# A change to a kernel

A Trainium2 kernel in raw Bass. Each change is traced through the code before it is run; then its result is given, and at the end why.

## The inputs

From the reference program:

~~~python
kernel_name = 'mk_flamingo_gated_d1_seqx_r8_5c7a4e'
~~~

The reference program's inputs, by name, type and shape:

~~~text
x: float32 [4, 256, 256]
ctx_512: float32 [4, 256, 64]
g_xattn: float32 [1]
g_ffn: float32 [1]
L0_xattn_Wq: float32 [64, 64]
L0_xattn_Wk: float32 [64, 64]
L0_xattn_gamma_raw: float32 []
L0_ffn_gate_w: float32 [8, 256]
L0_ffn_w_gate: float32 [8, 256, 176]
L0_ffn_w_up: float32 [8, 256, 176]
L0_ffn_w_down: float32 [8, 176, 256]
L0_ffn_sw_gate: float32 [256, 704]
L0_ffn_sw_up: float32 [256, 704]
L0_ffn_sw_down: float32 [704, 256]
L0_ffn_shared_gate_w: float32 [256, 1]
~~~

## The kernel

This version passes the check below. Parts that the changes do not touch are left out, as marked.

~~~python
from contextlib import ExitStack
import concourse.bass as bass
from concourse import mybir
ALU = mybir.AluOpType
ACT = mybir.ActivationFunctionType
F32 = mybir.dt.float32
F32R = mybir.dt.float32r
U32 = mybir.dt.uint32
P = 128
NB, NTOK, D, DC = 4, 256, 256, 64
KD = D // P
E, EI, SI = 8, 176, 704
MOE_CH = E * EI // P
CHUNKS = (E * EI + SI) // P
SH_CH = CHUNKS - MOE_CH
TAIL = E * EI + SI - CHUNKS * P
SLOTS = CHUNKS // 2 + 1
TOPK = int(NTOK * 0.3)
ROUNDS = (TOPK + 7) // 8
EPS = 1e-5
CW = 10
TOPK_DONE = [1, 2, 4, 6, 8, ROUNDS]
C_SLOT = SH_CH // 2 + 1
C_SLOTS = SLOTS - C_SLOT
BIG = 3.0e38
assert SH_CH == 5 and CHUNKS == 16 and TAIL == 64 and NTOK == 2 * P
PIECE = 1024
PIECES = [("gu", (0, 1)), ("gu", (2, 3)), ("wd", (0, 1, 2, 3)), ("gu", (4, CHUNKS)),
          ("gu", (5, 6)), ("gu", (7, 8)), ("wd", (4, 5, 6, 7)), ("gu", (9, 10)), ("gu", (11, 12)),
          ("wd", (8, 9, 10, 11)), ("gu", (13, 14)), ("wd", (12, 13, 14, 15)), ("gu", (15,))]
C_IOTA, C_HALF, C_SCAL, C_GW = P, P + 8, P + 9, P + 12
CONST = C_GW + KD * CW
WCOLS = PIECE * (len(PIECES) - 1) + 512
RING = 5
DOWN_PAD, END_PAD, H_PAD = 112, 16, 120
EARLY = 6
QUIET = 4
WARM_LOAD, WARM_CTX, WARM_QK, WARM_SIM, WARM_ROUND, WARM_STATS, WARM_Y = 6, 5, 2, 2, 2, 6, 1
GU = [n for n, (what, _) in enumerate(PIECES) if what == "gu"]
WD = [n for n, (what, _) in enumerate(PIECES) if what == "wd"]
DOWN_AT = PIECE * (len(GU) - 1) + 512 + DOWN_PAD
W_SB = DOWN_AT + PIECE * len(WD) + END_PAD
def sb_column(n):
    return PIECE * GU.index(n) if n in GU else DOWN_AT + PIECE * WD.index(n)
def place(kind, chunk):
    for n, (what, chunks) in enumerate(PIECES):
        if what == kind and chunk in chunks:
            return n, sb_column(n) + chunks.index(chunk) * (512 if kind == "gu" else 256)
def gu_at(chunk):
    return place("gu", chunk)
def wd_at(chunk):
    if chunk == CHUNKS:
        n, col = gu_at(CHUNKS)
        return n, col + 256
    return place("wd", chunk)
def chunks_of(m):
    if m < SH_CH // 2:
        return 2 * m, 2 * m + 1
    if m < C_SLOT:
        return SH_CH - 1, CHUNKS
    return tuple(c for c in (2 * m - 1, 2 * m) if c < CHUNKS)
def pieces_in(m):
    two = C_SLOT - 1
    if m < two:
        return [EARLY + m]
    if m == two:
        return [EARLY + m, EARLY + m + 1]
    return [n for n in (EARLY + m + 1,) if n < len(PIECES)]
def columns(m):
    return NTOK * len(chunks_of(m))
def build(nc, x, qk_in, const, wpack, out):
    x_v = x.rearrange("b (r p) d -> p (b r) d", p=P)
    out_v = out.rearrange("b (r p) d -> p (b r) d", p=P)
    NSLOT = NB * SLOTS
    with ExitStack() as ctx:
        def sb(name, shape, dt=F32):
            return ctx.enter_context(nc.sbuf_tensor(name, shape, dt))
        def sem(name):
            return ctx.enter_context(nc.semaphore(name))
        def bank(name):
            return ctx.enter_context(nc.psum_tensor(name, [P, 512], F32))
        gate_ps = [bank("gate0"), bank("gate1")]
        up_ps = [bank("up0"), bank("up1")]
        sim_ps = bank("sim_ps")
        down_ps = [bank("down0"), bank("down1")]
        misc_ps = bank("misc")
        th_ps = sim_ps
        xs = sb("xs", [P, 2 * NB, D])
        qk_sb = sb("qk_sb", [P, 2 * DC + NB * NTOK])
        w_qk = qk_sb[:, 0:2 * DC]
        ctxT = qk_sb[:, 2 * DC:]
        qT = sb("qT", [P, NB * NTOK])
        kT = sb("kT", [P, NB * NTOK])
        const_sb = sb("const_sb", [P, CONST])
        ident = const_sb[:, 0:P]
        iota8 = const_sb[:, C_IOTA:C_IOTA + 8]
        minus_half = const_sb[:, C_HALF:C_HALF + 1]
        scal_sb = const_sb[:, C_SCAL:C_SCAL + 3]
        gw_raw = const_sb[:, C_GW:C_GW + KD * CW]
        ones = nc.const_aps.tensor(1.0, (P, 512), mybir.dt.bfloat16)
        tscal = sb("tscal", [P, 3])
        coef = sb("coef", [P, 4])
        c_res, c_adj, c_ffn = coef[:, 1:2], coef[:, 2:3], tscal[:, 1:2]
        gw = sb("gw", [P, KD, 2 * CW], F32R)
        shared_w = sb("shared_w", [P, NB, 2])
        raw = sb("raw", [P, RING, PIECE])
        w_hi = sb("w_hi", [P, W_SB], F32R)
        w_lo = sb("w_lo", [P, W_SB], F32R)
        sim = sb("sim", [P, NB - 1, 2, NTOK])
        work = sb("work", [P, 2, NTOK])
        top8 = sb("top8", [P, 2, 8])
        th1 = sb("th1", [P, 2, NTOK])
        adj = sb("adj", [P, 2, NTOK])
        base0 = sb("base0", [P, 2, D])
        st1 = sb("st1", [P, 2, 6])
        mv1 = sb("mv1", [P, NB, 2, 2])
        ln1 = sb("ln1", [P, NB, 4, 2])
        st2 = sb("st2", [P, 2, 6])
        mv2 = sb("mv2", [P, 2, 2])
        rs2 = sb("rs2", [P, 2, 2])
        y = sb("y", [P, 2, D])
        yT_hi = sb("yT_hi", [P, NB, 2 * NTOK], F32R)
        yT_lo = sb("yT_lo", [P, NB, 2 * NTOK], F32R)
        lg = sb("lg", [P, 2, CW])
        lmax = sb("lmax", [P, 2, 8])
        lidx = sb("lidx", [P, 2, 8], U32)
        lidf = sb("lidf", [P, 2, 2])
        dz = sb("dz", [P, 2, 2])
        tdz = sb("tdz", [P, 2, 2])
        wts = sb("wts", [P, 2, 3])
        pick = sb("pick", [P, 2, 2, E])
        comb = sb("comb", [P, 2, E])
        cT = sb("cT", [E, NTOK])
        c_sb = sb("c_sb", [P, 2, NTOK])
        act_in = sb("act_in", [P, 1])
        act_out = sb("act_out", [P, 1])
        sb("h_pad", [P, H_PAD])
        silu_sb = sb("silu_sb", [P, 2, 512])
        h32 = sb("h32", [P, 2, 512])
        h_hi = sb("h_hi", [P, 3, 512], F32R)
        h_lo = sb("h_lo", [P, 3, 512], F32R)
        st0 = sb("st0", [P, 2, 6])
        pair = sb("pair", [P, 2, 2, 2])
        qk0_in, ctx_in, const_in = (sem(n) for n in ("qk0_in", "ctx_in", "const_in"))
        c_in = sem("c_in")
        x_in = [sem(f"x_in{b}") for b in range(NB)]
        raw_in = [sem(f"raw_in{s}") for s in range(RING)]
        out_sent = sem("out_sent")
        qk_ready, sim_ready, adjT_ready, yT_ready, logit_ready, cT_ready = (sem(n) for n in (
            "qk_ready", "sim_ready", "adjT_ready", "yT_ready", "logit_ready", "cT_ready"))
        gu_ready, down_done = sem("gu_ready"), sem("down_done")
        tscal_done, q_copied, sim_copied, tanh_done, th1_done, base_done = (sem(n) for n in (
            "tscal_done", "q_copied", "sim_copied", "tanh_done", "th1_done", "base_done"))
        yhi_done, tdz_done, cT_copied, silu_done, hhi_done, whi_done = (sem(n) for n in (
            "yhi_done", "tdz_done", "cT_copied", "silu_done", "hhi_done", "whi_done"))
        zeroed, xstat_step, mv1_done, topk_step, adj_done, x2a_done, x2_done = (sem(n) for n in (
            "zeroed", "xstat_step", "mv1_done", "topk_step", "adj_done", "x2a_done", "x2_done"))
        stat2_step, mv2_done, y_done, ylo_done, route_step, dz_done, comb_done = (sem(n) for n in (
            "stat2_step", "mv2_done", "y_done", "ylo_done", "route_step", "dz_done", "comb_done"))
        t2_done, hid_done, shared_added, out_done, k_copied, shared_done = (sem(n) for n in (
            "t2_done", "hid_done", "shared_added", "out_done", "k_copied", "shared_done"))
        first_rows_done = sem("first_rows_done")
        first_stat, pair_step = sem("first_stat"), sem("pair_step")
        rest_zeroed = sem("rest_zeroed")
        lg_copied, tail_lo_done = sem("lg_copied"), sem("tail_lo_done")
        x2_ready, x2_copied, var_ready = sem("x2_ready"), sem("x2_copied"), sem("var_ready")
        gw_split, coef_step, ln1_step, ln1_done = (sem(n) for n in (
            "gw_split", "coef_step", "ln1_step", "ln1_done"))
        rs2_step, rs2_done, wlo_done, hlo_done = (sem(n) for n in (
            "rs2_step", "rs2_done", "wlo_done", "hlo_done"))
        def later_sim_bank(b):
            return {1: sim_ps, 2: down_ps[0], 3: up_ps[1]}[b]
        def sim_bank(b, r):
            if b == 0:
                return (misc_ps, down_ps[1])[r][:, 0:NTOK]
            return later_sim_bank(b)[:, r * NTOK:(r + 1) * NTOK]
        def th1_of(b, r):
            return th1[:, r, :] if b == 0 else th_ps[:, r * NTOK:(r + 1) * NTOK]
        def x2_of_first(r):
            return (gate_ps[1], sim_ps)[r][:, 0:D]
        def yT_of_first(r, k):
            if r == 0:
                return misc_ps[:, k * P:(k + 1) * P]
            return down_ps[k][:, 0:P]
        def y_parts(tile, r):
            return tile[:, 0, :].rearrange("p (k r n) -> p k r n", k=KD, r=2)[:, :, r, :]
        def high_of_y(b, k):
            return 2 + k if b == 0 else b + 3
        def low_of_y(b):
            return b + 3
        def qk_bank(b):
            return (gate_ps[0], gate_ps[1], up_ps[0])[b - 1]
        def first_qk(h):
            return up_ps[1 - h][:, 0:P]
        def low_made(eng, s):
            eng.wait_ge(hlo_done, s + 1)
            if s % SLOTS == C_SLOT - 1:
                eng.wait_ge(tail_lo_done, s // SLOTS + 1)
        def expert_rows(g, r):
            if g < NB - 1:
                return down_ps[0][:, r * D:(r + 1) * D]
            return (down_ps[0], sim_ps)[r][:, 0:D]
        def shared_rows(r):
            return down_ps[1][:, r * D:(r + 1) * D]
        block = ctx.enter_context(nc.Block())
        @block.sync
        def _(sp):
            def spread_c(b):
                sp.wait_ge(cT_copied, b + 1)
                if b >= 2:
                    sp.wait_ge(hid_done, C_SLOTS * (b - 1))
                sp.dma_start(c_sb[:, b % 2, :], cT[:, None, :].to_broadcast([E, P // E, NTOK])).then_inc(c_in, 16)
            first = 2 * DC + NTOK
            sp.dma_start(qk_sb[0:DC, 0:first], qk_in[:, 0:first]).then_inc(qk0_in, 16)
            sp.dma_start(xs[:, 0:2, :], x_v[:, 0:2, :]).then_inc(x_in[0], 16)
            for n in range(len(PIECES)):
                if n == len(PIECES) - 1:
                    spread_c(0)
                if n >= RING:
                    sp.wait_ge(wlo_done, n - RING + 1)
                w = min(PIECE, WCOLS - n * PIECE)
                sp.dma_start(raw[:, n % RING, 0:w], wpack[:, n * PIECE:n * PIECE + w]).then_inc(raw_in[n % RING], 16)
                if n == 0:
                    sp.dma_start(qk_sb[0:DC, first:], qk_in[:, first:]).then_inc(ctx_in, 16)
                if 1 <= n < NB:
                    b = n
                    sp.dma_start(xs[:, 2 * b:2 * b + 2, :], x_v[:, 2 * b:2 * b + 2, :]).then_inc(x_in[b], 16)
            for b in range(NB):
                if b + 1 < NB:
                    spread_c(b + 1)
                for i in (2 * b, 2 * b + 1):
                    sp.wait_ge(out_done, i + 1)
                    sp.dma_start(out_v[:, i, :], xs[:, i, :]).then_inc(out_sent, 16)
            sp.wait_ge(out_sent, 16 * 2 * NB)
        @block.tensor
        def _(pe):
            def query_key(b, ps):
                pe.matmul(ps[:, 0:NTOK], w_qk[0:DC, :], ctxT[0:DC, b * NTOK:(b + 1) * NTOK],
                          start=True, stop=True).then_inc(qk_ready, 1)
            def first_query_key():
                pe.wait_ge(rest_zeroed, 3)
                for h in range(2):
                    pe.matmul(first_qk(h), w_qk, ctxT[:, h * P:(h + 1) * P], start=True, stop=True).then_inc(qk_ready, 1)
            def first_similarity():
                def scores(r, h):
                    return pe.matmul(sim_bank(0, r)[:, h * P:(h + 1) * P], qT[:, r * P:(r + 1) * P],
                                     kT[:, h * P:(h + 1) * P], start=True, stop=True)
                for h in range(2):
                    pe.wait_ge(q_copied, h + 1)
                    pe.wait_ge(k_copied, h + 1)
                    if h == 0:
                        scores(0, 0)
                scores(0, 1).then_inc(sim_ready, 1)
                scores(1, 0)
                scores(1, 1).then_inc(sim_ready, 1)
            def similarity(b):
                pe.wait_ge(q_copied, b + 2)
                pe.wait_ge(k_copied, b + 2)
                for r in range(2):
                    i = 2 * b + r
                    pe.matmul(sim_bank(b, r), qT[0:DC, i * P:(i + 1) * P], kT[0:DC, b * NTOK:(b + 1) * NTOK],
                              start=True, stop=True).then_inc(sim_ready, 1)
            def first_base():
                pe.wait_ge(const_in, 16)
                pe.wait_ge(base_done, 2)
                pe.wait_ge(sim_copied, 1)
                for r in range(2):
                    pe.matmul(x2_of_first(r), ident, base0[:, r, :], start=True, stop=False, skip_group_check=True)
            def first_x2():
                pe.wait_ge(sim_copied, NB - 1)
                def turned(c, r):
                    return pe.matmul(x2_of_first(r)[:, c * P:(c + 1) * P], adj[:, c, r * P:(r + 1) * P], ident,
                                     start=False, stop=(c == 1), skip_group_check=True)
                def straight(r):
                    return pe.matmul(x2_of_first(r), ident, adj[:, r, :], start=False, stop=False, skip_group_check=True)
                pe.wait_ge(adj_done, 1)
                straight(0)
                turned(0, 0)
                pe.wait_ge(adj_done, 2)
                turned(1, 0).then_inc(x2_ready, 1)
                turned(0, 1)
                straight(1)
                turned(1, 1).then_inc(x2_ready, 1)
            def first_transpose_y():
                pe.wait_ge(y_done, 1)
                for k in range(KD):
                    last = pe.transpose(yT_of_first(0, k), y[:, 0, k * P:(k + 1) * P], ident)
                last.then_inc(yT_ready, 1)
                keep_warm(WARM_Y)
                for k in range(KD):
                    pe.wait_ge(y_done, 2 + k)
                    pe.transpose(yT_of_first(1, k), y[:, 1, k * P:(k + 1) * P], ident).then_inc(yT_ready, 1)
            def transpose_adj(b):
                for c in range(2):
                    pe.wait_ge(adj_done, 2 * b + c + 1)
                    for r in range(2):
                        last = pe.transpose(misc_ps[:, r * NTOK + c * P:r * NTOK + (c + 1) * P],
                                            adj[:, c, r * P:(r + 1) * P], ident)
                last.then_inc(adjT_ready, 1)
            def transpose_y(b):
                for r in range(2):
                    pe.wait_ge(y_done, 2 * b + r + 2)
                    for k in range(KD):
                        half = pe.transpose(misc_ps[:, k * NTOK + r * P:k * NTOK + (r + 1) * P],
                                            y[:, r, k * P:(k + 1) * P], ident)
                        if r == 1:
                            half.then_inc(yT_ready, 1)
            def logits(b):
                pe.wait_ge(yhi_done, high_of_y(b, 1))
                pe.wait_ge(ylo_done, low_of_y(b))
                pe.wait_ge(gw_split, 2)
                for r in range(2):
                    for k in range(KD):
                        at = slice(k * NTOK + r * P, k * NTOK + (r + 1) * P)
                        base = r * 2 * CW
                        pe.matmul(misc_ps[:, base:base + 2 * CW], yT_hi[:, b, at], gw[:, k, :],
                                  start=(k == 0), stop=False, skip_group_check=True)
                        last = pe.matmul(misc_ps[:, base:base + CW], yT_lo[:, b, at], gw[:, k, 0:CW],
                                         start=False, stop=(k == KD - 1), skip_group_check=True)
                last.then_inc(logit_ready, 1)
            def transpose_comb(b):
                pe.wait_ge(comb_done, b + 1)
                for r in range(2):
                    last = pe.transpose(misc_ps[0:E, r * P:(r + 1) * P], comb[:, r, :], ident)
                last.then_inc(cT_ready, 1)
            def gate_up(s, between=None):
                g, m = s // SLOTS, s % SLOTS
                if s == 1:
                    pe.wait_ge(x2_copied, 2)
                if s >= 2:
                    pe.wait_ge(silu_done, s - 1)
                    pe.wait_ge(t2_done, s - 1)
                    if (s - 2) % SLOTS == C_SLOT - 1:
                        pe.wait_ge(tail_lo_done, g + 1)
                for q, c in enumerate(chunks_of(m)):
                    n, col = gu_at(c)
                    if g == 0:
                        pe.wait_ge(whi_done, n + 1)
                        pe.wait_ge(wlo_done, n + 1)
                    banks = (gate_ps, up_ps) if c < CHUNKS else (gate_ps,)
                    for y_part, parts in ((yT_hi, (w_hi, w_lo)), (yT_lo, (w_hi,))):
                        both = [(half, k) for half in range(len(banks)) for k in range(KD)]
                        if s == 0 and q == 0:
                            both = [(half, k) for k in range(KD) for half in range(len(banks))]
                        for half, k in both:
                            if m == 0 and q == 0 and half == 0:
                                pe.wait_ge(*((yhi_done, high_of_y(g, k)) if y_part is yT_hi else (ylo_done, low_of_y(g))))
                            wk = slice(col + (half * KD + k) * P, col + (half * KD + k + 1) * P)
                            for w in parts:
                                last = pe.matmul(banks[half][s % 2][:, q * NTOK:(q + 1) * NTOK], w[:, wk],
                                                 y_part[:, g, k * NTOK:(k + 1) * NTOK],
                                                 start=(y_part is yT_hi and k == 0 and w is w_hi),
                                                 stop=(y_part is yT_lo and k == KD - 1))
                    if q == 0 and between is not None:
                        between()
                last.then_inc(gu_ready, 1)
            def down(s):
                g, m = s // SLOTS, s % SLOTS
                pe.wait_ge(hhi_done, s + 1)
                if m == 0 and g >= 1:
                    pe.wait_ge(shared_added, 2 * g)
                if m == C_SLOT and g >= 1:
                    pe.wait_ge(out_done, 2 * g)
                chunks = chunks_of(m)
                if g == 0:
                    for c in chunks:
                        pe.wait_ge(whi_done, wd_at(c)[0] + 1)
                        pe.wait_ge(wlo_done, wd_at(c)[0] + 1)
                def rows_of_sum(r):
                    return expert_rows(g, r) if m >= C_SLOT else shared_rows(r)
                def rows(q, r):
                    return slice(q * NTOK + r * P, q * NTOK + (r + 1) * P)
                def high_times_both(q, r):
                    at = wd_at(chunks[q])[1]
                    new_bank = r == 0 or (m == C_SLOT and g == NB - 1)
                    pe.matmul(rows_of_sum(r), h_hi[:, s % 3, rows(q, r)], w_hi[:, at:at + D],
                              start=m in (0, C_SLOT) and q == 0 and new_bank, stop=False, skip_group_check=True)
                    return pe.matmul(rows_of_sum(r), h_hi[:, s % 3, rows(q, r)], w_lo[:, at:at + D],
                                     start=False, stop=chunks[q] == CHUNKS, skip_group_check=True)
                def low_times_high(q, r):
                    at = wd_at(chunks[q])[1]
                    return pe.matmul(rows_of_sum(r), h_lo[:, s % 3, rows(q, r)], w_hi[:, at:at + D],
                                     start=False, stop=m == SLOTS - 1, skip_group_check=True)
                if s == NSLOT - 1:
                    high_times_both(0, 0)
                    low_made(pe, s)
                    low_times_high(0, 0).then_inc(first_rows_done, 1)
                    high_times_both(0, 1)
                    low_times_high(0, 1).then_inc(down_done, 1)
                    return
                low = [q for q, c in enumerate(chunks) if c < CHUNKS]
                for q in low:
                    for r in range(2):
                        high_times_both(q, r)
                low_made(pe, s)
                for q in low:
                    for r in range(2):
                        last = low_times_high(q, r)
                if CHUNKS in chunks:
                    for r in range(2):
                        last = high_times_both(1, r)
                last.then_inc(down_done, 1)
            def keep_warm(n, ps=gate_ps[0]):
                for _ in range(n):
                    pe.matmul(ps[:, :], ones[:, 0:P], ones, start=True, stop=True)
            keep_warm(WARM_LOAD)
            pe.wait_ge(qk0_in, 16)
            first_query_key()
            first_similarity()
            keep_warm(WARM_CTX, up_ps[1])
            pe.wait_ge(ctx_in, 16)
            for b in range(1, NB):
                query_key(b, qk_bank(b))
                keep_warm(WARM_QK, up_ps[1])
            for b in range(1, NB):
                similarity(b)
                keep_warm(WARM_SIM)
            first_base()
            for half_round in range(2 * (ROUNDS - 3), 2 * (ROUNDS - 1) + 1):
                pe.wait_ge(topk_step, 2 * half_round)
                keep_warm(WARM_ROUND)
            first_x2()
            keep_warm(WARM_STATS)
            first_transpose_y()
            for s in range(NSLOT):
                g, m = s // SLOTS, s % SLOTS
                gate_up(s, between={0: lambda: logits(g), 2: lambda: transpose_comb(g)}.get(m))
                if m == 8 and g + 1 < NB:
                    transpose_y(g + 1)
                if s >= 2:
                    down(s - 2)
                if m == 6 and g + 1 < NB:
                    pe.wait_ge(cT_copied, g + 1)
                    transpose_adj(g + 1)
            down(NSLOT - 2)
            down(NSLOT - 1)
        @block.scalar
        def _(act):
            def weights_hi(n):
                w = min(PIECE, WCOLS - n * PIECE)
                act.wait_ge(raw_in[n % RING], 16 * (n // RING + 1))
                act.activation(w_hi[:, sb_column(n):sb_column(n) + w], raw[:, n % RING, 0:w], ACT.Copy).then_inc(whi_done, 1)
            def copy_q(b):
                act.wait_ge(qk_ready, b + 2)
                act.activation(qT[0:DC, b * NTOK:(b + 1) * NTOK], qk_bank(b)[0:DC, 0:NTOK], ACT.Copy).then_inc(q_copied, 1)
            def first_copy_q():
                for h in range(2):
                    act.wait_ge(qk_ready, h + 1)
                    act.activation(qT[0:DC, h * P:(h + 1) * P], first_qk(h)[0:DC, :], ACT.Copy).then_inc(q_copied, 1)
            def copy_k(b):
                act.activation(kT[0:DC, b * NTOK:(b + 1) * NTOK], qk_bank(b)[DC:2 * DC, 0:NTOK], ACT.Copy).then_inc(k_copied, 1)
            def copy_sim(b):
                act.wait_ge(sim_ready, 2 * b + 2)
                act.activation(sim[:, b - 1, :, :], later_sim_bank(b)[:, :], ACT.Copy).then_inc(sim_copied, 1)
            def tanh_sim(b):
                if b == 0:
                    for r in range(2):
                        act.wait_ge(topk_step, 3 + r)
                        act.activation(th1[:, r, :], sim_bank(0, r), ACT.Tanh, scale=1.0 / 32).then_inc(tanh_done, 1)
                    act.wait_ge(tanh_done, 2)
                    act.wait_ge(coef_step, 4)
                    act.activation(th1[:, :, :], th1[:, :, :], ACT.Identity, bias=c_adj, scale=c_adj).then_inc(th1_done, 1)
                    return
                act.wait_ge(sim_copied, b)
                if b == 1:
                    act.wait_ge(x2_copied, 2)
                if b >= 2:
                    act.wait_ge(x2a_done, b - 1)
                act.activation(th_ps[:, :], sim[:, b - 1, :, :], ACT.Tanh, scale=1.0 / 32).then_inc(tanh_done, 1)
                act.wait_ge(tanh_done, b + 2)
                act.activation(th_ps[:, :], th_ps[:, :], ACT.Identity, bias=c_adj, scale=c_adj).then_inc(th1_done, 1)
            def residual_base(b):
                act.wait_ge(ln1_done, b + 1)
                if b >= 1:
                    act.wait_ge(adj_done, 2 * (b + 1))
                for r in range(2):
                    base = base0[:, r, :] if b == 0 else th_ps[:, r * D:(r + 1) * D]
                    act.activation(base, xs[:, 2 * b + r, :], ACT.Identity,
                                   bias=ln1[:, b, 3, r:r + 1], scale=ln1[:, b, 2, r:r + 1]).then_inc(base_done, 1)
            def first_split_y():
                def keep_x2(r):
                    act.wait_ge(y_done, 1 + KD * r)
                    act.activation(xs[:, r, :], x2_of_first(r), ACT.Copy).then_inc(x2_copied, 1)
                keep_x2(0)
                act.wait_ge(yT_ready, 1)
                act.activation(y_parts(yT_hi, 0), misc_ps[:, 0:KD * P].rearrange("p (k n) -> p k n", k=KD),
                               ACT.Copy).then_inc(yhi_done, 1)
                for k in range(KD):
                    act.wait_ge(yT_ready, 2 + k)
                    act.activation(y_parts(yT_hi, 1)[:, k, :], yT_of_first(1, k), ACT.Copy).then_inc(yhi_done, 1)
                keep_x2(1)
            def split_y(b):
                act.wait_ge(yT_ready, KD * (b + 1) + 1)
                act.activation(yT_hi[:, b, :], misc_ps[:, :], ACT.Copy).then_inc(yhi_done, 1)
            def copy_cT(b):
                act.wait_ge(cT_ready, b + 1)
                if b >= 1:
                    act.wait_ge(c_in, 16 * b)
                act.activation(cT[:, :], misc_ps[0:E, 0:NTOK], ACT.Copy).then_inc(cT_copied, 1)
            def silu(s):
                m = s % SLOTS
                cols = columns(m)
                act.wait_ge(gu_ready, s + 1)
# ... lines 504 to 513 left out
            def hidden_hi(s):
                act.wait_ge(t2_done, s + 1)
                if s >= 3:
                    act.wait_ge(down_done, s - 2)
                cols = columns(s % SLOTS)
                if s % SLOTS == C_SLOT - 1:
                    rows = slice(P - TAIL, P)
                    act.activation(h_hi[:, s % 3, 0:NTOK], h32[:, s % 2, 0:NTOK], ACT.Copy)
                    act.activation(h_hi[rows, s % 3, NTOK:], gate_ps[s % 2][rows, NTOK:], ACT.Copy).then_inc(hhi_done, 1)
                else:
                    act.activation(h_hi[:, s % 3, 0:cols], h32[:, s % 2, 0:cols], ACT.Copy).then_inc(hhi_done, 1)
# ... lines 525 to 565 left out
        def _(dve):
            def stats(tile, st, mv, step, done, count):
                for r in range(2):
                    dve.bn_stats(st[:, r, :], tile[:, r, :]).then_inc(step, 1)
                for r in range(2):
                    dve.wait_ge(step, 2 * count + r + 1)
                    dve.bn_aggr(mv[:, r, :], st[:, r, :]).then_inc(done, 1)
            def first_x_stats():
                dve.wait_ge(x_in[0], 16)
                for r in range(2):
                    dve.bn_stats(st0[:, r, :], xs[:, r, :]).then_inc(first_stat, 1)
            def x_stats(b):
                dve.wait_ge(x_in[b], 16)
                if b >= 2:
                    dve.wait_ge(mv1_done, 2 * (b - 1))
                stats(xs[:, 2 * b:2 * b + 2, :], st1, mv1[:, b, :, :], xstat_step, mv1_done, b - 1)
            def topk_rounds(b, first, end):
                def follow(n):
                    if n >= 2:
                        dve.wait_ge(topk_step, n - 1)
                def source(k, r):
                    if k > 0:
                        return work[:, r, :]
                    return sim_bank(0, r) if b == 0 else sim[:, b - 1, r, :]
                for k in range(first, end):
                    n = b * (4 * ROUNDS - 2) + 4 * k
# ... lines 592 to 601 left out
            def adjacency_tile(b, r):
                kth = TOPK - 8 * (ROUNDS - 1) - 1
                dve.wait_ge(topk_step, (b + 1) * (4 * ROUNDS - 2) - 1 + r)
                scores = sim_bank(0, r) if b == 0 else sim[:, b - 1, r, :]
                dve.scalar_tensor_tensor(adj[:, r, :], scores, top8[:, r, kth:kth + 1], th1_of(b, r),
                                         ALU.is_ge, ALU.mult).then_inc(adj_done, 1)
            def adjacency(b):
                dve.wait_ge(th1_done, b + 1)
                dve.wait_ge(adjT_ready, b - 1) if b >= 2 else dve.wait_ge(x2_ready, 2)
                for r in range(2):
                    adjacency_tile(b, r)
            def first_adjacency():
                n = 4 * (ROUNDS - 1)
                dve.wait_ge(th1_done, 1)
                for r in range(2):
                    dve.wait_ge(topk_step, n - 1 + r)
                    dve.max(top8[:, r, :], work[:, r, :]).then_inc(topk_step, 1)
                    adjacency_tile(0, r)
            def first_stats():
                for r in range(2):
                    dve.wait_ge(x2_ready, r + 1)
                    dve.bn_stats(st2[:, r, :], x2_of_first(r)).then_inc(stat2_step, 1)
                    dve.wait_ge(stat2_step, r + 1)
                    dve.bn_aggr(mv2[:, r, :], st2[:, r, :]).then_inc(mv2_done, 1)
                    dve.wait_ge(mv2_done, r + 1)
                    dve.tensor_scalar(rs2[:, 0, r:r + 1], mv2[:, r, 1:2], EPS, None, ALU.add).then_inc(var_ready, 1)
            def first_normalise():
                dve.wait_ge(rs2_done, 1)
                dve.tensor_scalar(y[:, 0, :], x2_of_first(0), mv2[:, 0, 0:1], rs2[:, 1, 0:1],
                                  ALU.subtract, ALU.mult).then_inc(y_done, 1)
                dve.wait_ge(rs2_done, 2)
                for k in range(KD):
                    at = slice(k * P, (k + 1) * P)
                    dve.tensor_scalar(y[:, 1, at], x2_of_first(1)[:, at], mv2[:, 1, 0:1], rs2[:, 1, 1:2],
                                      ALU.subtract, ALU.mult).then_inc(y_done, 1)
            def first_y_lo():
                dve.wait_ge(yhi_done, 1)
                dve.tensor_tensor(y_parts(yT_lo, 0), misc_ps[:, 0:KD * P].rearrange("p (k n) -> p k n", k=KD),
                                  y_parts(yT_hi, 0).bitcast(F32), ALU.subtract).then_inc(ylo_done, 1)
                for k in range(KD):
                    dve.wait_ge(yhi_done, 2 + k)
                    dve.tensor_tensor(y_parts(yT_lo, 1)[:, k, :], yT_of_first(1, k),
                                      y_parts(yT_hi, 1)[:, k, :].bitcast(F32), ALU.subtract).then_inc(ylo_done, 1)
            def finish_x2(b):
                xb = xs[:, 2 * b:2 * b + 2, :]
                dve.wait_ge(adj_done, 2 * (b + 1))
                dve.wait_ge(base_done, 2 * (b + 1))
                dve.tensor_tensor(xb, adj[:, :, :], th_ps[:, :].rearrange("p (r n) -> p r n", r=2),
                                  ALU.add).then_inc(x2a_done, 1)
                dve.wait_ge(x2a_done, b)
                dve.wait_ge(adjT_ready, b)
                dve.tensor_tensor(xb, misc_ps[:, :].rearrange("p (r n) -> p r n", r=2), xb,
                                  ALU.add).then_inc(x2_done, 1)
                dve.wait_ge(x2_done, b)
                stats(xb, st2, mv2, stat2_step, mv2_done, b)
            def normalise(b):
                dve.wait_ge(rs2_done, b + 2)
                dve.wait_ge(yT_ready, KD * b + 1)
                for r in range(2):
                    dve.tensor_scalar(y[:, r, :], xs[:, 2 * b + r, :], mv2[:, r, 0:1], rs2[:, 1, r:r + 1],
                                      ALU.subtract, ALU.mult).then_inc(y_done, 1)
            def y_lo(b):
                dve.wait_ge(yhi_done, high_of_y(b, 1))
                dve.tensor_tensor(yT_lo[:, b, :], misc_ps[:, :], yT_hi[:, b, :].bitcast(F32),
                                  ALU.subtract).then_inc(ylo_done, 1)
            ROUTE = 11
# ... lines 668 to 724 left out
            def tail_lo(g):
                s = g * SLOTS + C_SLOT - 1
                dve.wait_ge(hhi_done, s + 1)
                dve.tensor_tensor(h_hi[0:TAIL, s % 3, NTOK:], gate_ps[s % 2][P - TAIL:P, NTOK:],
                                  h_hi[P - TAIL:P, s % 3, NTOK:].bitcast(F32), ALU.subtract).then_inc(tail_lo_done, 1)
            def add_shared(b):
                dve.wait_ge(shared_done, b + 1)
                dve.wait_ge(down_done, SLOTS * b + C_SLOT)
                for r in range(2):
                    xr = xs[:, 2 * b + r, :]
                    dve.scalar_tensor_tensor(xr, shared_rows(r), shared_w[:, b, r:r + 1], xr,
                                             ALU.mult, ALU.add).then_inc(shared_added, 1)
            def add_experts(b):
                dve.wait_ge(shared_added, 2 * (b + 1))
                if b < NB - 1:
                    xb = xs[:, 2 * b:2 * b + 2, :]
                    dve.wait_ge(down_done, SLOTS * (b + 1))
                    dve.scalar_tensor_tensor(xb, down_ps[0][:, :].rearrange("p (r n) -> p r n", r=2), c_ffn, xb,
                                             ALU.mult, ALU.add).then_inc(out_done, 2)
                    return
                for r in range(2):
                    xr = xs[:, 2 * b + r, :]
                    dve.wait_ge(*((first_rows_done, 1) if r == 0 else (down_done, NSLOT)))
                    dve.scalar_tensor_tensor(xr, expert_rows(b, r), c_ffn, xr, ALU.mult, ALU.add).then_inc(out_done, 1)
            dve.memset(act_in[:, :], 0.0).then_inc(zeroed, 1)
            dve.memset(qk_sb[DC:P, 0:2 * DC + NTOK], 0.0).then_inc(rest_zeroed, 1)
            dve.memset(qT[DC:P, 0:NTOK], 0.0).then_inc(rest_zeroed, 1)
            dve.memset(kT[DC:P, 0:NTOK], 0.0).then_inc(rest_zeroed, 1)
            for h in range(2):
                dve.wait_ge(qk_ready, h + 1)
                dve.tensor_copy(kT[0:DC, h * P:(h + 1) * P], first_qk(h)[DC:2 * DC, :]).then_inc(k_copied, 1)
            first_x_stats()
            topk_rounds(0, 0, ROUNDS - 1)
            first_adjacency()
            first_stats()
            first_normalise()
            first_y_lo()
            x_stats(1)
            for s in range(NSLOT):
                g, m = s // SLOTS, s % SLOTS
                b = g + 1
                if m == 0:
                    if b < NB:
                        topk_rounds(b, 0, 1)
                    route_first(g)
                if m == 7 and b < NB:
                    finish_x2(b)
                    if b + 1 < NB:
                        x_stats(b + 1)
                    normalise(b)
                if m == 8 and b < NB:
                    y_lo(b)
                hidden(s)
                if m == 0:
                    route_second(g)
                if m == 3 and g >= 1:
                    add_experts(g - 1)
                if m == (8 if b < NB else 6):
                    add_shared(g)
                if m < 5 and b < NB:
                    first, end = TOPK_DONE[m:m + 2]
                    topk_rounds(b, first, end - (m == 2))
                    if m == 2:
                        tail_lo(g)
                        topk_rounds(b, end - 1, end)
                elif m == 2:
                    tail_lo(g)
                if m == 5 and b < NB:
                    adjacency(b)
            add_experts(NB - 1)
        @block.gpsimd
        def _(pool):
            def first_mean_variance(var_eps):
                even, odd = slice(1, 3), slice(4, 6)
                pool.wait_ge(first_stat, 2)
                pool.tensor_tensor(pair[:, 0, :, :], st0[:, :, even], st0[:, :, odd], ALU.add).then_inc(pair_step, 1)
                pool.tensor_tensor(pair[:, 1, :, :], st0[:, :, even], st0[:, :, odd], ALU.subtract).then_inc(pair_step, 1)
                pool.wait_ge(pair_step, 1)
                pool.tensor_scalar(mv1[:, 0, :, 0], pair[:, 0, :, 0], 0.5, None, ALU.mult)
                pool.tensor_scalar(mv1[:, 0, :, 1], pair[:, 0, :, 1], 1.0 / D, EPS, ALU.mult, ALU.add).then_inc(pair_step, 1)
                pool.wait_ge(pair_step, 2)
                pool.tensor_tensor(pair[:, 1, :, 1], pair[:, 1, :, 0], pair[:, 1, :, 0], ALU.mult).then_inc(pair_step, 1)
                pool.wait_ge(pair_step, 4)
                pool.tensor_scalar(pair[:, 1, :, 1], pair[:, 1, :, 1], 0.25, None, ALU.mult).then_inc(pair_step, 1)
                pool.wait_ge(pair_step, 5)
                pool.tensor_tensor(var_eps, pair[:, 1, :, 1], mv1[:, 0, :, 1], ALU.add).then_inc(ln1_step, 1)
            def ln1_coefficients(b):
                v = ln1[:, b, :, :]
                n = 4 * b
                if b == 0:
                    first_mean_variance(v[:, 0, :])
                else:
                    pool.wait_ge(mv1_done, 2 * b)
                    pool.tensor_scalar(v[:, 0, :], mv1[:, b, :, 1], EPS, None, ALU.add).then_inc(ln1_step, 1)
                pool.wait_ge(ln1_step, n + 1)
                pool.tensor_tensor(v[:, 1, :], v[:, 0, :], half_col, ALU.pow).then_inc(ln1_step, 1)
                pool.wait_ge(ln1_step, n + 2)
                pool.tensor_scalar(v[:, 1, :], v[:, 1, :], c_res, None, ALU.mult).then_inc(ln1_step, 1)
                pool.wait_ge(ln1_step, n + 3)
                pool.tensor_scalar(v[:, 2, :], v[:, 1, :], 1.0, None, ALU.add)
                pool.tensor_tensor(v[:, 3, :], v[:, 1, :], mv1[:, b, :, 0], ALU.mult).then_inc(ln1_step, 1)
                pool.wait_ge(ln1_step, n + 4)
                pool.tensor_scalar(v[:, 3, :], v[:, 3, :], -1.0, None, ALU.mult).then_inc(ln1_done, 1)
            def first_rstd2():
                for r in range(2):
                    pool.wait_ge(var_ready, r + 1)
                    pool.tensor_tensor(rs2[:, 1, r:r + 1], rs2[:, 0, r:r + 1], minus_half, ALU.pow).then_inc(rs2_done, 1)
            def rstd2(b):
                pool.wait_ge(mv2_done, 2 * (b + 1))
                pool.tensor_scalar(rs2[:, 0, :], mv2[:, :, 1], EPS, None, ALU.add).then_inc(rs2_step, 1)
                pool.wait_ge(rs2_step, b)
                pool.tensor_tensor(rs2[:, 1, :], rs2[:, 0, :], half_col, ALU.pow).then_inc(rs2_done, 1)
            def weights_lo(n):
                w = min(PIECE, WCOLS - n * PIECE)
                cols = slice(sb_column(n), sb_column(n) + w)
                pool.wait_ge(whi_done, n + 1)
                pool.tensor_tensor(w_lo[:, cols], raw[:, n % RING, 0:w], w_hi[:, cols].bitcast(F32),
                                   ALU.subtract).then_inc(wlo_done, 1)
            def hidden_lo(s):
                cols = NTOK * sum(c < CHUNKS for c in chunks_of(s % SLOTS))
                pool.wait_ge(hhi_done, s + 1)
                pool.tensor_tensor(h_lo[:, s % 3, 0:cols], h32[:, s % 2, 0:cols], h_hi[:, s % 3, 0:cols].bitcast(F32),
                                   ALU.subtract).then_inc(hlo_done, 1)
            half_col = minus_half.to_broadcast([P, 2])
            pool.dma_start(const_sb[:, :], const).then_inc(const_in, 16)
            pool.wait_ge(tscal_done, 2)
            pool.tensor_scalar(coef[:, 3:4], tscal[:, 2:3], 0.125, 0.125, ALU.mult, ALU.add).then_inc(coef_step, 1)
            pool.tensor_scalar(coef[:, 0:1], tscal[:, 2:3], -0.5, 0.5, ALU.mult, ALU.add).then_inc(coef_step, 1)
            pool.wait_ge(coef_step, 2)
            pool.tensor_tensor(coef[:, 2:3], coef[:, 3:4], tscal[:, 0:1], ALU.mult).then_inc(coef_step, 1)
            pool.tensor_tensor(coef[:, 1:2], coef[:, 0:1], tscal[:, 0:1], ALU.mult).then_inc(coef_step, 1)
            pool.wait_ge(coef_step, 4)
            ln1_coefficients(0)
            gw_in = gw_raw.rearrange("p (k e) -> p k e", k=KD)
            pool.tensor_copy(gw[:, :, 0:CW], gw_in).then_inc(gw_split, 1)
            pool.wait_ge(gw_split, 1)
            pool.tensor_tensor(gw[:, :, CW:2 * CW], gw_in, gw[:, :, 0:CW].bitcast(F32), ALU.subtract).then_inc(gw_split, 1)
            for n in range(EARLY):
                if n == QUIET:
                    first_rstd2()
                    pool.wait_ge(y_done, 1 + KD)
                weights_lo(n)
            ln1_coefficients(1)
            for s in range(NSLOT):
                g, m = s // SLOTS, s % SLOTS
                if m == 7 and g + 1 < NB:
                    rstd2(g + 1)
                hidden_lo(s)
                if g == 0:
                    for n in pieces_in(m):
                        weights_lo(n)
                if m == 1 and g >= 1 and g + 1 < NB:
                    ln1_coefficients(g + 1)
_SHAPE = (NB, NTOK, D)
def kernel(x, ctx_512, g_xattn, g_ffn, L0_xattn_Wq, L0_xattn_Wk, L0_xattn_gamma_raw, L0_ffn_gate_w, L0_ffn_w_gate,
           L0_ffn_w_up, L0_ffn_w_down, L0_ffn_sw_gate, L0_ffn_sw_up, L0_ffn_sw_down, L0_ffn_shared_gate_w):
    import numpy as np
    import concourse.bacc as bacc
    from concourse.bass_utils import run_bass_kernel_spmd
    f = np.float32
    a = np.asarray
    def side_by_side(shared, experts):
        rows = experts.reshape(D, E, MOE_CH, P // E).transpose(0, 2, 1, 3).reshape(D, E * EI)
        return np.concatenate([shared[:, :SH_CH * P], rows, shared[:, SH_CH * P:]], axis=1)
    gate = side_by_side(a(L0_ffn_sw_gate), a(L0_ffn_w_gate).transpose(1, 0, 2))
    up = side_by_side(a(L0_ffn_sw_up), a(L0_ffn_w_up).transpose(1, 0, 2))
    down = side_by_side(a(L0_ffn_sw_down).T, a(L0_ffn_w_down).transpose(2, 0, 1)).T
    whole = CHUNKS * P
    gu = np.stack([gate[:, :whole], up[:, :whole]]).reshape(2, KD, P, CHUNKS, P).transpose(2, 3, 0, 1, 4)
    wd = down[:whole].reshape(CHUNKS, P, D).transpose(1, 0, 2)
    wpack = np.zeros((P, WCOLS), f)
    for kind, chunks in PIECES:
        for c in chunks:
            n, col = place(kind, c)
            at = n * PIECE + col - sb_column(n)
            if c == CHUNKS:
                both = np.concatenate([gate[:, whole:], up[:, whole:]], axis=1)
                wpack[:, at:at + 256] = both.reshape(KD, P, P).transpose(1, 0, 2).reshape(P, KD * P)
                wpack[:, at + 256:at + 512] = np.tile(down[whole:], (2, 1))
            elif kind == "gu":
                wpack[:, at:at + 512] = gu[:, c].reshape(P, 512)
            else:
                wpack[:, at:at + D] = wd[:, c]
    const = np.zeros((P, CONST), f)
    const[:, 0:P] = np.eye(P, dtype=f)
    const[:, C_IOTA:C_IOTA + 8] = np.arange(8, dtype=f)
    const[:, C_HALF] = -0.5
    for n, v in enumerate((g_xattn, g_ffn, L0_xattn_gamma_raw)):
        const[:, C_SCAL + n] = a(v).reshape(-1)[0]
    gw = const[:, C_GW:].reshape(P, KD, CW)
    gw[:, :, 0:E] = a(L0_ffn_gate_w).T.reshape(KD, P, E).transpose(1, 0, 2)
    gw[:, :, E] = a(L0_ffn_shared_gate_w).reshape(KD, P).T
    const[:, C_GW:] = gw.reshape(P, KD * CW)
    arrays = {
        "x": np.ascontiguousarray(x),
        "qk_in": np.concatenate([a(L0_xattn_Wq).T, a(L0_xattn_Wk).T,
                                 a(ctx_512).transpose(2, 0, 1).reshape(DC, NB * NTOK)], axis=1),
        "const": const,
        "wpack": wpack,
    }
    nc = bacc.Bacc("TRN2", target_bir_lowering=False, num_devices=1)
    aps = [nc.dram_tensor(n, v.shape, mybir.dt.from_np(v.dtype), kind="ExternalInput").ap() for n, v in arrays.items()]
    out = nc.dram_tensor("out", _SHAPE, F32, kind="ExternalOutput").ap()
    build(nc, *aps, out)
    r = run_bass_kernel_spmd(nc, [arrays], core_ids=[0])
    return r.results[0]["out"]
~~~

## The check

Each version is built for the chip and then run in the instruction-level simulator with its race detector on. The run must end, and the outputs must be finite and agree with the reference within bounds. A version can fail by a data race, a semaphore race, a deadlock, NaN or inf, wrong values, a read of memory that it has not written, or a refusal by the build. The simulator fills memory that was never written with NaN and refuses most reads of bytes that still belong to an earlier tile.

## Change 1, to the kernel above

~~~diff
--- before.py
+++ after.py
@@ -35,7 +35,7 @@
 DOWN_PAD, END_PAD, H_PAD = 112, 16, 120
 EARLY = 6
 QUIET = 4
-WARM_LOAD, WARM_CTX, WARM_QK, WARM_SIM, WARM_ROUND, WARM_STATS, WARM_Y = 6, 5, 2, 2, 2, 6, 1
+WARM_LOAD, WARM_CTX, WARM_QK, WARM_SIM, WARM_ROUND, WARM_STATS, WARM_Y = 6, 5, 1, 1, 2, 6, 1
 GU = [n for n, (what, _) in enumerate(PIECES) if what == "gu"]
 WD = [n for n, (what, _) in enumerate(PIECES) if what == "wd"]
 DOWN_AT = PIECE * (len(GU) - 1) + 512 + DOWN_PAD
@@ -161,7 +161,7 @@
             "t2_done", "hid_done", "shared_added", "out_done", "k_copied", "shared_done"))
         first_rows_done = sem("first_rows_done")
         first_stat, pair_step = sem("first_stat"), sem("pair_step")
-        rest_zeroed = sem("rest_zeroed")
+        rest_zeroed, later_zeroed = sem("rest_zeroed"), sem("later_zeroed")
         lg_copied, tail_lo_done = sem("lg_copied"), sem("tail_lo_done")
         x2_ready, x2_copied, var_ready = sem("x2_ready"), sem("x2_copied"), sem("var_ready")
         gw_split, coef_step, ln1_step, ln1_done = (sem(n) for n in (
@@ -235,7 +235,7 @@
         @block.tensor
         def _(pe):
             def query_key(b, ps):
-                pe.matmul(ps[:, 0:NTOK], w_qk[0:DC, :], ctxT[0:DC, b * NTOK:(b + 1) * NTOK],
+                pe.matmul(ps[:, 0:NTOK], w_qk, ctxT[:, b * NTOK:(b + 1) * NTOK],
                           start=True, stop=True).then_inc(qk_ready, 1)
             def first_query_key():
                 pe.wait_ge(rest_zeroed, 3)
@@ -258,7 +258,7 @@
                 pe.wait_ge(k_copied, b + 2)
                 for r in range(2):
                     i = 2 * b + r
-                    pe.matmul(sim_bank(b, r), qT[0:DC, i * P:(i + 1) * P], kT[0:DC, b * NTOK:(b + 1) * NTOK],
+                    pe.matmul(sim_bank(b, r), qT[:, i * P:(i + 1) * P], kT[:, b * NTOK:(b + 1) * NTOK],
                               start=True, stop=True).then_inc(sim_ready, 1)
             def first_base():
                 pe.wait_ge(const_in, 16)
@@ -409,6 +409,7 @@
             first_similarity()
             keep_warm(WARM_CTX, up_ps[1])
             pe.wait_ge(ctx_in, 16)
+            pe.wait_ge(later_zeroed, 3)
             for b in range(1, NB):
                 query_key(b, qk_bank(b))
                 keep_warm(WARM_QK, up_ps[1])
@@ -847,6 +848,10 @@
                                    ALU.subtract).then_inc(hlo_done, 1)
             half_col = minus_half.to_broadcast([P, 2])
             pool.dma_start(const_sb[:, :], const).then_inc(const_in, 16)
+            pool.memset(qk_sb[DC:P, 2 * DC + NTOK:], 0.0).then_inc(later_zeroed, 1)
+            pool.memset(qT[DC:P, NTOK:], 0.0).then_inc(later_zeroed, 1)
+            pool.memset(kT[DC:P, NTOK:], 0.0).then_inc(later_zeroed, 1)
+            pool.wait_ge(later_zeroed, 3)
             pool.wait_ge(tscal_done, 2)
             pool.tensor_scalar(coef[:, 3:4], tscal[:, 2:3], 0.125, 0.125, ALU.mult, ALU.add).then_inc(coef_step, 1)
             pool.tensor_scalar(coef[:, 0:1], tscal[:, 2:3], -0.5, 0.5, ALU.mult, ALU.add).then_inc(coef_step, 1)
~~~

### Trace

1. The diff, hunk by hunk.
   - Constants: WARM_QK 2→1, WARM_SIM 2→1, the counts of `keep_warm` matmuls after `query_key` (bank up_ps[1]) and after `similarity` (bank gate_ps[0]).
   - A new semaphore, `later_zeroed`.
   - `query_key`: operands go from `[0:DC]` (64 rows) to all 128 rows of `w_qk` and `ctxT`; output `ps[:, 0:NTOK]` unchanged.
   - `similarity`: `qT` and `kT` operands go from 64 to 128 rows.
   - PE: `pe.wait_ge(later_zeroed, 3)` after the `ctx_in` wait.
   - Pool: three memsets on partitions 64..127 of `qk_sb` columns 768.., `qT` columns 256.., `kT` columns 256..; then a wait for 3.

2. Who writes rows 64..127 of `w_qk`? The DVE line `dve.memset(qk_sb[DC:P, 0:2 * DC + NTOK], 0.0)`. First, the widths: 2*DC = 128 and NTOK = 256, so that covers columns 0..383. Step 1's "768.." is wrong: the Pool memset starts at column 384. `w_qk` is columns 0..127, inside the DVE part. PE passes `rest_zeroed` 3 in `first_query_key` before any `query_key`, so these bytes are written and ordered.

3. `ctxT` is `qk_sb[:, 128:]`. `query_key(1)` reads ctxT columns 256..511, which are qk_sb 384..639; `query_key(3)` reads 896..1151. The tensor has 128 + 1024 = 1152 columns. Pool's `qk_sb[DC:P, 384:]` covers 384..1151 exactly. No column is missed between 383 and 384.

4. Does the Pool memset touch bytes that a DMA writes? The DMAs write `qk_sb[0:DC, 0:first]` and `qk_sb[0:DC, first:]`, with first = 384, on partitions 0..63. The memsets are on 64..127. Disjoint.

5. `qT`: `copy_q(b)` for b = 1..3 writes `qT[0:DC, b*256:(b+1)*256]`, rows 0..63. `similarity(1)` reads `qT[:, 256:384]` for i = 2 and 384:512 for i = 3; `similarity(3)` reads i = 6, 7, columns 768..1023. Pool zeroes rows 64..127, columns 256..1023. All read cells have a writer. `kT` is the same: `similarity(b)` reads `kT[:, b*256:(b+1)*256]`, the low rows written by ACT `copy_k(b)` to `kT[0:DC]`, the high rows by Pool.

6. Ordering of Pool's writes before PE's reads. Each memset has its own increment on completion. Only three increments of `later_zeroed` exist, so value 3 needs all three, in whatever order they finish. PE waits for 3 before `query_key(1)` and therefore before `similarity`. Several memsets from one engine on one semaphore with only the full count awaited cannot be met by a subset.

7. Do other reads touch the newly zeroed bytes before then? `first_query_key` reads ctxT columns 0..255, i.e. qk_sb 128..383. `first_similarity` reads `qT[:, r*P:(r+1)*P]` for r = 0, 1, columns 0..255, and kT 0..255. None reaches the Pool regions. The DVE memsets of `qT[DC:P, 0:NTOK]` and `kT[DC:P, 0:NTOK]` end at column 255, where Pool's begin. No WAW overlap.

8. Could the wait deadlock? Pool's order is: DMA start, three memsets, wait 3, then `tscal_done` 2. The memsets depend on nothing. PE's wait is reached after `first_similarity`, whose inputs come from ACT and DVE copies. Pool needs nothing from PE before its memsets, so no cycle closes. `tscal_done` comes from ACT in lines left out, presumably behind `const_in`, and the change adds nothing that ACT waits for beyond three finite memsets.

9. Are the values the same? Rows 64..127 of both operands are 0.0, so each product there is 0 × 0 and adds 0 to the fp32 sum. Stale NaN is excluded since both operands' high halves are written. The `query_key` output still has M = 128 columns of w_qk as output partitions and N = 256. `similarity` likewise has output [128, 256].

10. Operand legality. F32 matmul with K = 128 is the form `first_query_key` and `scores` use; both operands start at partition 0 and cover 128 rows. The Pool memset on partitions 64..127 of SBUF starts at 64, a quadrant boundary, with 64 rows. GpSimd may write SBUF; the Trainium skill bars it only from PSUM. `later_zeroed` is created before `block`, and the Pool block closes over the name. The semaphore count: the named lists add to roughly 80, under the 256 on the core, of which some are reserved.

11. Does the reduction of warm matmuls remove an ordering? `keep_warm` has no increments. In the query loop it writes up_ps[1] whole, while `first_qk(0)` is `up_ps[1][:, 0:P]`, read by ACT `first_copy_q` and DVE `kT` copies. Those readers are awaited through `q_copied` 2 and `k_copied` 2 in `first_similarity`, before WARM_CTX. Fewer writes leave this intact.
    The next real user of up_ps[1] is `similarity(3)` via `later_sim_bank`, a PE write after a PE write in order, with start=True. ACT then reads it after `sim_ready` 8.
    `keep_warm(WARM_SIM)` writes gate_ps[0], which is `qk_bank(1)`. Its first call follows `similarity(1)`, which awaited `q_copied` 3 and `k_copied` 3, the copies of bank gate_ps[0]. Is k_copied 3 really `copy_k(1)`? DVE gives two, ACT the rest, with PE passing 2 earlier; so 3 is `copy_k(1)`. The reads are over.

12. Does a row-tile change introduce a bank hazard? Earlier, K = 64 matmuls occupied only part of the rows while `keep_warm` ran with 128 rows; now all use the full array. The Trainium skill warns of different row tiles writing one bank; full-height tiles add no such mix. The banks written are distinct or PE-ordered: `similarity(b)` writes both halves of one bank with start=True. The second start clears `has_written` bits for the whole bank, but the first half is a finished single-matmul group, so its data stays.

13. Pool neighbours. After the memsets, `pool.tensor_scalar(coef[:, 3:4], ...)` reads tscal and touches other bytes. The skill's warning about one Q7 core reading another's output is met by the explicit wait, though nothing on Pool reads those bytes. DMA descriptor generation for `const_sb` precedes the memsets and its destination is elsewhere. The shared port with DVE can only delay.

14. SBUF space is unchanged: no tensor is added, and a semaphore takes no column of it.

15. Weighing. No fault was found. The riskiest new access is the read of `qT` and `kT` rows 64..127, columns 256..1023, in `similarity`; it is closed by the Pool memsets over exactly that range and by `pe.wait_ge(later_zeroed, 3)`. Remaining doubt lies in the left-out lines and in a timing-dependent hazard that the shorter warm runs might expose, for which the printed waits give no opening. The forecast is a pass.

Verdict before the run: it passes the check (chance of passing: 95 in 100).

### Result

The version passed the check.

## Why change 1 passed

A near version failed with a data race:

~~~text
RaceCondition: Serialization hazard (Pool instruction with Q7 core 0 writing SBUF partitions 64-79 then Pool instruction with Q7 core 4 writing SBUF partitions 64-79): the earlier instruction is Pool instruction #8 and engine Pool is only synchronized with Pool instructions through #4 when the current instruction issues; two Q7 cores both reading, or both writing, the same 16 SBUF partitions at the same time can corrupt data and hang the Pool engine (seen on trn2 hardware). Make the Pool engine wait for the earlier instruction's completion before it issues the current one.
Earlier instruction:
[cut]
~~~

From that version to this one:

~~~diff
--- before.py
+++ after.py
@@ -852,4 +852,5 @@
             pool.memset(qT[DC:P, NTOK:], 0.0).then_inc(later_zeroed, 1)
             pool.memset(kT[DC:P, NTOK:], 0.0).then_inc(later_zeroed, 1)
+            pool.wait_ge(later_zeroed, 3)
             pool.wait_ge(tscal_done, 2)
             pool.tensor_scalar(coef[:, 3:4], tscal[:, 2:3], 0.125, 0.125, ALU.mult, ALU.add).then_inc(coef_step, 1)
~~~

The place that could break is on Pool, not on PE. Each memset covers `[DC:P]`, partitions 64 to 127. Q7 cores are counted from the operand's start partition, so core 0 writes 64-79. The next compute instruction, `pool.tensor_scalar(coef[:, 3:4], ...)`, starts at partition 0, so its core 4 writes 64-79. The bytes differ, but two cores would write the same 16 partitions, and program order on Pool does not hold one core back for another.

`pool.wait_ge(later_zeroed, 3)` closes this. The three memsets give exactly three increments, so all are complete before `coef` is written.

The near version lacks only that line. Its message names core 0 then core 4, both writing 64-79, with Pool synchronized only through instruction #4 when the later one issues. The tensors are not named. The pair is likely one of the memsets, probably the last, and the first `coef` instruction. PE's own wait for 3 orders PE alone, and `tscal_done` did not supply the order in that run.

The deciding rule comes from the message. The Trainium skill's GPSIMD page supports the missing barrier between cores. The message says that the overlap can corrupt data and hang the engine on trn2. No chip run is shown for this kernel (not run).

The trace in hindsight. The forecast was right, but the deciding hazard was not traced. Step 13 came nearest: it credited the explicit wait with "one Q7 core reading another's output". The hazard is two cores writing partitions 64-79, which needs no shared bytes.

Step 15 ranked the PE read of `qT` and `kT` as riskiest and left the Pool wait unmentioned. Steps 2 to 7 close the PE side soundly.

Step 1's "columns 768.." is false: 2 * 64 + 256 = 384, as step 2 corrected. Step 10's "roughly 80" semaphores recounts to 72, still under the 256 on the core, of which some are reserved.

Step 8 guessed at left-out lines for `tscal_done`. The pass settles that doubt, and step 15's about the shorter warm runs, for the simulator only.

To carry over. When Pool instructions on operands starting at partition 64 are placed before ones starting at partition 0, map Q7 cores from each start partition, and check that Pool itself waits for the earlier ones to complete even if they share no bytes.
